# A change to a kernel

A Trainium2 kernel in raw Bass. Each change is traced through the code before it is run; then its result is given, and at the end why.

## The inputs

From the reference program:

~~~python
kernel_name = 'mk_prb_d2_jaxref_r8_79d5a0'
~~~

The reference program's inputs, by name, type and shape:

~~~text
L0_attn_hidden_states: float32 [1, 1024, 512]
L0_attn_Wq: float32 [512, 512]
L0_attn_Wkv: float32 [512, 32]
L0_attn_Wo: float32 [512, 512]
L0_ffn_qweight: int32 [8, 512, 16]
L0_ffn_lut4: float32 [512, 16]
L0_ffn_lut8: float32 [512, 256]
L0_ffn_bias: float32 [512]
L1_attn_wq: float32 [4096, 512]
L1_attn_wk: float32 [1024, 512]
L1_attn_wv: float32 [1024, 512]
L1_attn_wo: float32 [512, 4096]
L1_ffn_gate_w: float32 [1376, 512]
L1_ffn_up_w: float32 [1376, 512]
L1_ffn_down_w: float32 [512, 1376]
L1_ffn_gate_a: float32 [16, 512]
L1_ffn_gate_b: float32 [1376, 16]
L1_ffn_up_a: float32 [16, 512]
L1_ffn_up_b: float32 [1376, 16]
L1_ffn_down_a: float32 [16, 1376]
L1_ffn_down_b: float32 [512, 16]
~~~

## The kernel

This version passes the check below. Parts that the changes do not touch are left out, as marked.

~~~python
from contextlib import ExitStack
import concourse.bass as bass
from concourse import mybir
ALU = mybir.AluOpType
ACT = mybir.ActivationFunctionType
AX = mybir.AxisListType
F32 = mybir.dt.float32
F32R = mybir.dt.float32r
BF16 = mybir.dt.bfloat16
I32 = mybir.dt.int32
P = 128
S, D = 1024, 512
ST, DT, BLK = S // P, D // P, 512
NB = S // BLK
EARLY = 6
EPS = 1e-5
H0, HD0 = 32, 16
HG0 = H0 // 4
AUX, K_ROWS, T_ROWS = 112, 121, 124
QPARTS = (0, 1, 0, 1, 0, 1, 2)
QT = H0 * HD0 // P
NQ = QT * NB
QRING = 4
# ... lines 24 to 30 stand in the diff
FH, RANK = 1376, 16
FT = -(-FH // P)
FLAST = FH - (FT - 1) * P
RS, RROWS = 32, 96
BEGIN = 2 * P
class Count:
    def __init__(self, sem):
        self.sem, self.n = sem, 0
    def inc(self, ins, by=1):
        ins.then_inc(self.sem, by)
        self.n += by
        return self.n
def products(pe, out, left, right, first, last):
    (lh, ll), (rh, rl) = left, right
    pe.matmul(out, lh, rh, start=first, stop=False)
    pe.matmul(out, lh, rl, start=False, stop=False)
    return pe.matmul(out, ll, rh, start=False, stop=last)
def build(nc, a):
    ctx = ExitStack()
    with ctx:
        def sb(name, shape, dt):
            return ctx.enter_context(nc.sbuf_tensor(name, shape, dt))
        keep = {
# ... lines 54 to 56 left out
            "identf": sb("identf", [P, P], F32),
# ... lines 58 to 62 left out
        keep["raw"] = sb("raw2", [P, 6, BLK], F32)
        keep["araw"] = sb("araw", [P, 2 * DT + FT, RANK], F32)
        keep["rot"] = sb("rot", [P, 3 * NB * BLK], F32)
        layer1(nc, a, keep)
        gated(nc, a, keep)
class Norm:
    def __init__(self, nc, ctx, keep, name, xn, bank):
        def sb(n, shape, dt=F32):
            return ctx.enter_context(nc.sbuf_tensor(name + n, shape, dt))
        def sem(n):
            return ctx.enter_context(nc.semaphore(name + n))
        self.x, self.xn, self.bank = keep["resid"], xn, bank
        self.xth, self.xtl, self.identf = keep["xth"], keep["xtl"], keep["identf"]
# ... lines 76 to 78 left out
        self.step = sem("norm_step")
# ... lines 80 to 82 left out
    def vector(self, nc, dve, arrived, meanwhile=lambda: None):
        step = Count(self.step)
        for st in range(ST):
            if arrived:
                arrived(dve, st)
                n = step.inc(nc.vector.bn_stats(self.stats[:, st, :], self.x[:, st, :]))
        for st in range(ST):
            if arrived:
                dve.wait_ge(self.step, st + 1)
            n = step.inc(nc.vector.bn_aggr(self.mv[:, st, :], self.stats[:, st, :]))
# ... lines 93 to 96 left out
        n = step.inc(nc.vector.reciprocal(self.r[:], self.sd[:]))
        dve.wait_ge(self.step, n)
        n = step.inc(nc.vector.tensor_tensor(self.t[:], self.r[:], self.r[:], ALU.mult))
        dve.wait_ge(self.step, n)
        n = step.inc(nc.vector.tensor_tensor(self.t[:], self.t[:], self.veps[:], ALU.mult))
        dve.wait_ge(self.step, n)
        n = step.inc(nc.vector.tensor_scalar(self.t[:], self.t[:], -0.5, 1.5, ALU.mult, ALU.add))
        dve.wait_ge(self.step, n)
        n = step.inc(nc.vector.tensor_tensor(self.rstd[:], self.r[:], self.t[:], ALU.mult))
# ... lines 106 to 118 left out
    def tensor(self, nc, pe, tiles):
        for st in tiles:
            pe.wait_ge(self.xn_ready, st + 1)
            for c in range(DT):
                last = nc.tensor.transpose(self.bank(st)[:, c * P:(c + 1) * P], self.xn[:, st, c * P:(c + 1) * P], self.identf[:])
# ... lines 124 to 134 left out
def interleave(main, side):
    out, at = [], 0
    for i, step in enumerate(main):
        out.append(step)
        want = (i + 1) * len(side) // len(main)
        out += side[at:want]
        at = want
    return out
def layer0(nc, a, keep):
    ctx = ExitStack()
    with ctx:
        def sb(name, shape, dt=F32):
            return ctx.enter_context(nc.sbuf_tensor(name, shape, dt))
        def sem(name):
            return ctx.enter_context(nc.semaphore(name))
        resid, xth, xtl = keep["resid"], keep["xth"], keep["xtl"]
        identf, identb, masku = keep["identf"], keep["identb"], keep["masku"]
        ps = ctx.enter_context(nc.psum_tensor("ps0", [P, 8, 512], F32))
# ... lines 153 to 161 left out
        qstack = sb("qstack", [P, H0, S], BF16)
# ... lines 163 to 167 left out
        negm = sb("negm", [P, 2, H0])
        mrows = sb("mrows", [H0, 3, P], BF16)
        acc_sb, rden = sb("acc_sb", [P, P]), sb("rden", [P, 4])
        biasb = sb("biasb", [P, D])
        mrest = biasb[0:H0, 0:P]
        qw = sb("qw", [P, NPLANE, DT, WORDS], I32)
        lutl = sb("lutl", [P, DT, CODES_L])
# ... lines 175 to 177 left out
        with ExitStack() as early:
            def sbe(name, shape, dt=F32):
                return early.enter_context(nc.sbuf_tensor(name, shape, dt))
            wkv = sbe("wkv", [P, DT, 2 * HD0])
            vrows = sbe("vrows", [P, S])
            wkh, wkl = sbe("wkh", [P, DT, P], F32R), sbe("wkl", [P, DT, P], F32R)
            rest = sbe("rest", [P, 2, BLK])
            kparts = [sbe(f"kpart{i}", [P, S], BF16) for i in range(3)]
            qparts = [sbe(f"qpart{i}", [P, QRING, BLK], BF16) for i in range(3)]
        with ExitStack() as late:
            def sbl(name, shape, dt=F32):
                return late.enter_context(nc.sbuf_tensor(name, shape, dt))
            pt = sbl("pt0", [P, PT0, BLK])
            woh, wol = sbl("woh", [P, DT, D], F32R), sbl("wol", [P, DT, D], F32R)
            atth, attl = sbl("atth", [P, 2, DT, P], F32R), sbl("attl", [P, 2, DT, P], F32R)
        luth = qstack[:, 0:2, :].rearrange("p h s -> p (h s)").bitcast(F32).rearrange("p (c k) -> p c k", c=DT)
# ... lines 194 to 202 left out
        wk_high, wk_low, wq_high, wq_low, wo_high, wo_low = (sem(n) for n in ("wk_high", "wk_low", "wq_high", "wq_low", "wo_high", "wo_low"))
        k_ps, v_ps, q_ps = sem("k_ps"), sem("v_ps"), sem("q_ps")
# ... lines 205 to 210 stand in the diff
        t_filled, exp_done, av_done = sem("t_filled"), sem("exp_done"), sem("av_done")
        acc_copied, acc_turned, norm_step, head_done = (sem(n) for n in ("acc_copied", "acc_turned", "norm_step", "head_done"))
# ... lines 213 to 215 left out
        o_ps, y_ps, xb_ready, t_ready, x1_ready = (sem(n) for n in ("o_ps", "y_ps", "xb_ready", "t_ready", "x1_ready"))
        any_turned, any_step, flag_ready = sem("any_turned"), sem("any_step"), sem("flag_ready")
        rare_step, rare_w, rare_turned, rare_split, rare_y, rare_used = (
            sem(n) for n in ("rare_step", "rare_w", "rare_turned", "rare_split", "rare_y", "rare_used"))
# ... lines 220 to 226 stand in the diff
        def m_bank(t, j):
            return j % m_slots(t) * (4 // m_slots(t))
        TB = (4, 5, 0, 1)
        ACCB, TURNB = 6, 7
        def k_index(b):
            return b * (QT + 1)
        def q_index(n):
            return n + 1 + n // QT
        def q_bank(n):
            return ps[:, 3 + n % 4, :]
        def q_slot(part, n):
            return qparts[part][:, n % QRING, :]
# ... lines 239 to 244 stand in the diff
        def lead(t):
            return min(t + 1, 3 if t >= LATE else 2)
        def place(t, kt, odd):
            return kt % 4 if t >= LATE else (odd * (t + 1) + kt) % 2
        def distance(t, hg, kt):
            return 2 if t < LATE or (isinstance(hg, int) and hg == 0 and kt < 2) else 4
        def groups(eng, t, step):
            step(t, 0, 0, (t, 1, 1))
            with eng.Fori(0, 2) as pair:
                step(t, pair * 2 + 1, 1, (t, pair * 2 + 2, 0))
                step(t, pair * 2 + 2, 0, (t, pair * 2 + 3, 1))
            for hg in range(5, HG0 - 1):
                step(t, hg, hg % 2, (t, hg + 1, 1 - hg % 2))
            step(t, HG0 - 1, 1, (t + 1, 0, 0) if t + 1 < ST else None)
        MORE = 2
        def maxima_beside(t, hg):
            if isinstance(hg, int) and hg >= HG0 - MORE:
                return (t + 2, hg - (HG0 - MORE)) if t + 2 < ST else None
            return (t + 1, hg + MORE) if t + 1 < ST else None
        def turns_maxima(t, hg):
            return isinstance(hg, int) and hg == HG0 - MORE and t + 1 < ST
        @block.sync
        def _(sp):
            for i in range(4):
                sp.dma_start(resid[:, 2 * i:2 * i + 2, :], a["x"].rearrange("(t p) d -> p t d", p=P)[:, 2 * i:2 * i + 2, :]).then_inc(x_in[i], 16)
            sp.dma_start(identf[:], a["identf"]).then_inc(const_in, 16)
# ... lines 271 to 273 left out
            sp.dma_start(wl[:], a["wq0"].rearrange("(c p) n -> p c n", p=P)).then_inc(wq_in, 16)
            sp.dma_start(qw[:], a["qw"].rearrange("l (c p) w -> p l c w", p=P)).then_inc(qw_in, 16)
            sp.dma_start(biasb[:], a["bias"].partition_broadcast(P)).then_inc(bias_in, 16)
# ... lines 277 to 290 stand in the diff
            for t in range(ST):
                sp.wait_ge(m_split, 3 * t + 3)
                if t:
                    sp.wait_ge(m_rows, 48 * t)
# ... lines 295 to 300 stand in the diff
            sp.wait_ge(luth_in, 16)
        @block.tensor
        def _(pe):
            pe.wait_ge(const_in, 48)
            norm.tensor(nc, pe, range(EARLY))
            def project_k(b):
                pe.wait_ge(norm.low_ready, ST // NB * (b + 1))
                for c in range(DT):
                    last = products(pe, bank(b), (wkh[:, c, :], wkl[:, c, :]),
                                    (xth[:, c, b * BLK:(b + 1) * BLK], xtl[:, c, b * BLK:(b + 1) * BLK]), c == 0, c == DT - 1)
                last.then_inc(k_ps, 1)
            def project_q(n):
                qt, b = n % QT, n // QT
# ... lines 314 to 317 left out
                for c in range(DT):
                    last = products(pe, q_bank(n), (wqh[:, c, qt * P:(qt + 1) * P], wql[:, c, qt * P:(qt + 1) * P]),
                                    (xth[:, c, b * BLK:(b + 1) * BLK], xtl[:, c, b * BLK:(b + 1) * BLK]), c == 0, c == DT - 1)
# ... lines 321 to 326 left out
            for n in range(1, QT):
                project_q(n)
            project_k(1)
            for st in range(ST):
                pe.wait_ge(v_rows, st // (ST // NB) + 1)
                last = nc.tensor.transpose(ps[:, 2, st * 32:(st + 1) * 32], vrows[96:128, st * P:(st + 1) * P], identf[96:128, 96:128])
            last.then_inc(v_ps, 1)
            for n in range(QT, NQ):
                project_q(n)
            def m_scores(t, h, j):
                pe.wait_ge(m_free, h + (t * H0 + MCREDIT + 1 - m_slots(t)))
                b0 = m_bank(t, j)
                width = (t + 1) * P
                for c0 in range(0, width, 512):
                    w = min(512, width - c0)
                    diag = c0 + w == width
                    pe.matmul(ps[:, b0 + c0 // 512, 0:w], qstack[0:K_ROWS, h, t * P:(t + 1) * P],
                              kstack[0:K_ROWS, tri(t) + c0:tri(t) + c0 + w], start=True, stop=not diag)
                d = t * P
                last = pe.matmul(ps[:, b0 + d // 512, d % 512:d % 512 + P], identb[:], masku[:], start=False, stop=True)
                last.then_inc(m_filled, 1)
            def m_turn(t):
# ... lines 349 to 356 stand in the diff
                    pe.wait_ge(m_free, H0 * ST + MCREDIT)
                elif not (isinstance(n, int) and n < 2):
                    pe.wait_ge(exp_done, n + 1 - distance(t, hg, kt))
                if t and isinstance(hg, int) and hg == 0 and kt == 0:
                    pe.wait_ge(m_rows, 48 * (t + 1))
                out = ps[:, TB[place(t, kt, odd)], :].rearrange("p (h q) -> p h q", h=4)
                q = qstack[0:T_ROWS, bass.ds(hg * 4, 4), t * P:(t + 1) * P]
# ... lines 364 to 368 left out
            def values(t, hg, kt, odd):
                if kt == 0 and not (t == 0 and isinstance(hg, int) and hg == 0):
                    pe.wait_ge(acc_copied, hg + HG0 * t)
# ... lines 372 to 376 left out
            def unit_group(t, hg, odd, following):
                head = isinstance(hg, int) and hg == 0
# ... lines 379 to 388 left out
                        main.append(ahead.pop(0))
                main += ahead
                beside = maxima_beside(t, hg)
                side = [lambda j=j: m_scores(beside[0], beside[1] * 4 + j, j) for j in range(4)] if beside else []
                turned_here = turns_maxima(t, hg)
                if turned_here:
                    side.insert(min(1, len(side)), lambda: m_turn(t + 1))
                steps, at = [], 0
                for i, s in enumerate(main):
                    while at < len(side) and at * len(main) // len(side) <= i:
                        steps.append(side[at])
                        at += 1
                    steps.append(s)
                if not (t == 0 and head):
                    after = steps.index(side[min(1, len(side) - 1)]) + 1 if turned_here else 3
                    steps.insert(min(after, len(steps) - 1), lambda: turn(t, hg))
                for step in steps:
                    step()
            def turn(t, hg):
                u = hg + (HG0 * t - 1)
# ... lines 409 to 415 stand in the diff
            pe.wait_ge(kq_rest, NB + NQ)
# ... lines 417 to 423 stand in the diff
            for h in range(4 * MORE):
                m_scores(1, h, h % 4)
            pe.wait_ge(mask_ready, 1)
            nc.tensor.transpose(ps[0:1, 4, 0:P], maskf[:], identf[:]).then_inc(any_turned, 1)
            pe.wait_ge(flag_ready, 1)
# ... lines 429 to 437 stand in the diff
            for ot in range(DT):
                for c in range(DT):
                    last = nc.tensor.transpose(ps[:, c, ot * P:(ot + 1) * P], wl[:, ot, c * P:(c + 1) * P], identf[:])
            last.then_inc(wl_turned, 1)
            def turn_att(t):
                pe.wait_ge(head_done, HG0 * ST + 1)
                if t >= 2:
                    pe.wait_ge(att_low, t - 1)
                for c in range(DT):
                    last = nc.tensor.transpose(ps[:, 6 + t % 2, c * P:(c + 1) * P], xn[:, t, c * P:(c + 1) * P], identf[:])
# ... lines 448 to 467 left out
            with pe.If(some > 0):
                pe.wait_ge(rare_w, 1)
                for ot in range(DT):
                    for c in range(DT):
                        last = nc.tensor.transpose(ps[:, c, ot * P:(ot + 1) * P], wl[:, ot, c * P:(c + 1) * P], identf[:])
# ... lines 473 to 482 left out
        def _(act):
            act.wait_ge(wkv_in, 16)
            nc.scalar.activation(wkh[:, :, 0:AUX].rearrange("p c (r d) -> p c r d", r=7),
                                 wkv[:, :, 0:HD0].unsqueeze(2).to_broadcast([P, DT, 7, HD0]), ACT.Copy).then_inc(wk_high, 1)
            nc.scalar.activation(wkh[:, :, AUX:P], wkv[:, :, HD0:2 * HD0], ACT.Copy).then_inc(wk_high, 1)
            norm.scalar_sqrt(nc, act)
            act.wait_ge(wq_in, 16)
            for c in range(DT):
                nc.scalar.activation(wqh[:, c, :].rearrange("p (q d h) -> p q d h", q=QT, d=HD0),
                                     wl[:, c, :].rearrange("p (q h d) -> p q d h", q=QT, d=HD0), ACT.Copy).then_inc(wq_high, 1)
            norm.scalar_high(nc, act)
            def two_parts(src, scale, n, out0, out1):
                nc.scalar.activation(out0, src, ACT.Copy, scale=scale).then_inc(kq_part[0], 1)
                act.wait_ge(kq_rest, n + 1)
                nc.scalar.activation(out1, rest[:, n % 2, :], ACT.Copy).then_inc(kq_part[1], 1)
            def k_parts(b):
                act.wait_ge(k_ps, b + 1)
                cols = slice(b * BLK, (b + 1) * BLK)
                nc.scalar.activation(vrows[96:128, cols], ps[96:128, b, :], ACT.Copy).then_inc(v_rows, 1)
                two_parts(bank(b), 1.0, k_index(b), kparts[0][:, cols], kparts[1][:, cols])
            def q_two_parts(n):
                act.wait_ge(q_ps, n + 1)
                slot_free(act, n)
                two_parts(q_bank(n), HD0 ** -0.5, q_index(n), q_slot(0, n), q_slot(1, n))
            k_parts(0)
            for n in range(QT):
# ... lines 509 to 519 left out
            nc.scalar.activation(vaug[:, :, 0:HD0], ps[:, 2, 0:ST * 32].rearrange("p (t d) -> p t d", t=ST)[:, :, HD0:32],
                                 ACT.Copy).then_inc(v_ready, 1)
            for n in range(QT, NQ):
                q_two_parts(n)
            def exponential(t, hg, kt, odd):
                n = unit(t, hg, kt)
                act.wait_ge(t_filled, n + 1)
                at = place(t, kt, odd)
                if not (isinstance(n, int) and n < 2):
                    act.wait_ge(av_done, n + 1 - distance(t, hg, kt))
                nc.scalar.activation(pt[:, at, :], ps[:, TB[at], :], ACT.Exp).then_inc(exp_done, 1)
            def unit_group(t, hg, odd, following):
# ... lines 532 to 539 left out
                if not (t == 0 and isinstance(hg, int) and hg == 0):
                    act.wait_ge(acc_turned, hg + HG0 * t)
# ... lines 542 to 561 left out
        def _(dve):
            dve.sem_inc(head_done, 1)
            nc.vector.memset(vaug[:], 0.0).then_inc(v_init, 1)
            dve.wait_ge(v_init, 1)
            nc.vector.memset(vaug[:, :, HD0:HD0 + 1], 1.0).then_inc(v_init, 1)
            nc.vector.memset(credit[:, 0:1], 0.0).then_inc(m_free, MCREDIT)
            def split_wkv():
                dve.wait_ge(wk_high, 2)
                nc.vector.tensor_tensor(wkl[:, :, 0:AUX].rearrange("p c (r d) -> p c r d", r=7),
                                        wkv[:, :, 0:HD0].unsqueeze(2).to_broadcast([P, DT, 7, HD0]),
                                        wkh[:, :, 0:AUX].bitcast(F32).rearrange("p c (r d) -> p c r d", r=7), ALU.subtract).then_inc(wk_low, 1)
                nc.vector.tensor_tensor(wkl[:, :, AUX:P], wkv[:, :, HD0:2 * HD0], wkh[:, :, AUX:P].bitcast(F32), ALU.subtract).then_inc(wk_low, 1)
            norm.vector(nc, dve, lambda e, st: e.wait_ge(x_in[st // 2], 16), split_wkv)
            def parts(src, scale, n, part0, part1, part2):
# ... lines 576 to 578 left out
                nc.vector.scalar_tensor_tensor(out=rest[:, n % 2, :], in0=src, scalar=scale, in1=part0,
# ... lines 580 to 588 left out
            def k_parts(b):
                dve.wait_ge(k_ps, b + 1)
                cols = slice(b * BLK, (b + 1) * BLK)
                n = k_index(b)
                parts(bank(b), 1.0, n, *(part[:, cols] for part in kparts))
# ... lines 594 to 596 left out
                for lo, hi in ((0, 32), (32, 64), (64, 96), (96, AUX)):
                    part = KPARTS[lo // HD0]
                    nc.vector.tensor_copy(kstack[lo:hi, whole + b * BLK:whole + (b + 1) * BLK], kparts[part][lo:hi, cols]).then_inc(k_placed, 1)
                dve.wait_ge(k_placed, 8 * b + 4)
                for t in range(4 * b, min(4 * b + 4, ST - 1)):
                    nc.vector.tensor_copy(kstack[0:AUX, tri(t):tri(t + 1)], kstack[0:AUX, whole:whole + (t + 1) * P]).then_inc(k_placed, 1)
            def q_parts(n):
# ... lines 604 to 614 stand in the diff
            bit_count = Count(bit_step)
            bit_count.n = 3
            def bit_op(ins):
                dve.wait_ge(bit_step, bit_count.inc(ins))
# ... lines 619 to 633 left out
            def take_codes(half):
                for i in range(4):
                    bit_op(nc.vector.tensor_scalar(taken[:, :, 4 * i:4 * i + 4].rearrange("p w k -> p k w"), shifted[:, 0, :, :],
                                                   4 * (4 * half + i), 15, ALU.logical_shift_right, ALU.bitwise_and))
                bit_op(nc.vector.tensor_copy(idx[:].rearrange("p (w j) -> p w j", j=32)[:, :, 16 * half:16 * half + 16], taken))
# ... lines 639 to 650 left out
            astep = Count(any_step)
            astep.inc(nc.vector.tensor_scalar(masks[:], enorm[:], EST_T, None, ALU.is_gt))
            dve.wait_ge(any_step, 1)
            nc.vector.tensor_reduce(maskf[:], masks[:], AX.X, ALU.max).then_inc(mask_ready, 1)
            def head_max(t, h, j):
                n = h + t * H0
                dve.wait_ge(m_filled, n + 1)
                width = (t + 1) * P
                nc.vector.tensor_reduce(negm[:, t % 2, bass.ds(h, 1)], ps[:, m_bank(t, j):m_bank(t, j) + 4 // m_slots(t), :].rearrange("p b c -> p (b c)")[:, 0:width],
                                        AX.X, ALU.max, negate=True).then_inc(m_free, 1)
            def maxima(t, hg, js=range(4)):
                for j in js:
                    head_max(t, hg * 4 + j, j)
            def split_max(t):
# ... lines 665 to 671 stand in the diff
                dve.wait_ge(any_step, 2 + t)
                nc.vector.tensor_copy(mrows[:, 1, :], mrest).then_inc(m_split, 1)
                dve.wait_ge(m_split, 3 * t + 2)
                nc.vector.tensor_tensor(mrows[:, 2, :], mrest, mrows[:, 1, :], ALU.subtract).then_inc(m_split, 1)
            def normalise(t, hg):
                u = hg + (HG0 * t - 1)
                dve.wait_ge(acc_turned, u + 1)
                src = ps[:, TURNB, 0:P].rearrange("p (h d) -> p h d", h=4)
                nc.vector.reciprocal(rden[:], src[:, :, HD0]).then_inc(norm_step, 1)
                dve.wait_ge(norm_step, u + 1)
                if isinstance(hg, int) and hg == 0:
                    dst = xn[:, t - 1, (H0 - 4) * HD0:H0 * HD0]
                else:
                    dst = xn[:, t, bass.ds(hg * 64 - 64, 64)]
                nc.vector.tensor_tensor(dst.rearrange("p (h d) -> p h d", h=4), src[:, :, 0:HD0],
                                        rden[:].unsqueeze(2).to_broadcast([P, 4, HD0]), ALU.mult).then_inc(head_done, 1)
            dve.wait_ge(xb_ready, ST)
            with dve.Fori(0, HG0) as hg:
                maxima(0, hg)
            split_max(0)
            for hg in range(MORE):
                maxima(1, hg)
            dve.wait_ge(any_turned, 1)
            nc.vector.tensor_reduce(flag[:], ps[0:1, 4, 0:P], AX.X, ALU.max).then_inc(flag_ready, 1)
            def group(t, hg):
                beside = maxima_beside(t, hg)
                if beside:
                    maxima(*beside, (0,))
                if turns_maxima(t, hg):
                    split_max(t + 1)
                if beside:
                    maxima(*beside, (1, 2, 3))
                if t or not (isinstance(hg, int) and hg == 0):
                    normalise(t, hg)
            for hg in range(HG0):
                group(0, hg)
                code_steps(hg)
            for t in range(1, ST):
                if t == DT:
                    dve.wait_ge(wo_low, DT)
# ... lines 712 to 714 left out
                for hg in range(5, HG0):
# ... lines 716 to 740 left out
            with dve.If(some > 0):
                step = Count(rare_step)
                dve.wait_ge(luth_in, 16)
                dve.wait_ge(x1_ready, ST)
                def chained(ins):
                    dve.wait_ge(rare_step, step.inc(ins))
                for level in range(NPLANE):
                    for j in range(32):
                        n = step.inc(nc.vector.tensor_scalar(rbits[:, j:DT * D:32], qw[:, level, :, :].rearrange("p c w -> p (c w)"),
# ... lines 750 to 785 left out
        def _(pool):
            for c in range(DT):
                pool.wait_ge(wq_high, c + 1)
                nc.gpsimd.tensor_tensor(wql[:, c, :].rearrange("p (q d h) -> p q d h", q=QT, d=HD0),
                                        wl[:, c, :].rearrange("p (q h d) -> p q d h", q=QT, d=HD0),
                                        wqh[:, c, :].bitcast(F32).rearrange("p (q d h) -> p q d h", q=QT, d=HD0), ALU.subtract).then_inc(wq_low, 1)
            pool.wait_ge(wq_low, DT)
            nc.gpsimd.memset(wl[:], 0.0).then_inc(wl_step, 1)
            pool.wait_ge(bias_in, 16)
# ... lines 795 to 800 stand in the diff
                        k = DT * c + ot
                        pool.wait_ge(wl_step, k + 1)
                        nc.gpsimd.tensor_scalar(onehot[:], idx[:, ot * D:(ot + 1) * D], float(c), lutl[:, ot, c:c + 1],
                                                ALU.is_equal, ALU.mult).then_inc(hot_made, 1)
                        pool.wait_ge(hot_made, k + 1)
                        nc.gpsimd.tensor_tensor(wl[:, ot, :], wl[:, ot, :], onehot[:], ALU.add).then_inc(wl_step, 1)
# ... lines 807 to 817 stand in the diff
PT_RING, W_RING, RAW_RING = 4, 3, 2
AHEAD = 3
NPAIR, NUNIT, NHEADS = len(PAIRS), len(UNITS), 2 * len(PAIRS)
NCHUNK, NFILL = 2 + G1, NB * (2 + G1)
ROT_STEPS = 4 + 9
NTOK = len(PAIRS) // 2
def group_steps(more):
    turns = [("turn", u) for u in range(NUNIT)]
    main = [[] for _ in PAIRS]
    for u, (j, k) in enumerate(UNITS):
# ... lines 828 to 831 left out
    for j in range(NPAIR):
        side = []
        if j + AHEAD < NPAIR:
            side += [("qk", 2 * (j + AHEAD)), ("qk", 2 * (j + AHEAD) + 1)]
        q, r = divmod(j, 4)
        if r == 0 and q:
            side.insert(0, ("out", 2 * q - 2))
            side.insert(2, ("out", 2 * q - 1))
        if more and 4 <= j < 4 + W_RING:
            side.append(("w", j - 4))
        if more and j >= NPAIR - 2:
            half = NFILL // 2
            for f in range((j - NPAIR + 2) * half, (j - NPAIR + 3) * half):
                side.append(("proj", f))
                if f % NB == NB - 1 and f // NB + W_RING < NCHUNK:
                    side.append(("w", f // NB + W_RING))
        out += interleave(main[j], side)
# ... lines 849 to 860 left out
BANK_KINDS = ("turn", "vturn", "out")
# ... lines 862 to 864 left out
class Place:
    def __init__(self, steps):
        self.fill, self.split = {}, {}
        fills = [s for s in steps if s[0] in BANK_KINDS]
        self.fills = fills
        n = 0
        for i, s in enumerate(fills):
# ... lines 872 to 875 left out
def layer1(nc, a, keep):
    ctx = ExitStack()
    with ctx:
        def sb(name, shape, dt=F32):
            return ctx.enter_context(nc.sbuf_tensor(name, shape, dt))
        def sem(name):
            return ctx.enter_context(nc.semaphore(name))
        resid, xth, xtl = keep["resid"], keep["xth"], keep["xtl"]
        identf, identb, masku = keep["identf"], keep["identb"], keep["masku"]
        ps = ctx.enter_context(nc.psum_tensor("ps1", [P, 8, 512], F32))
# ... lines 886 to 891 left out
        wh, wl = sb("wh", [P, W_RING, BLK], F32R), sb("wl1", [P, W_RING, BLK], F32R)
        woh, wol = sb("woh1", [P, G1, D], F32R), sb("wol1", [P, G1, D], F32R)
        raw = sb("raw", [P, RAW_RING, BLK])
        cos, sin = (keep["raw"][:, 2 * i:2 * i + 2, :].rearrange("p b c -> p (b c)") for i in range(2))
        kscale, tscale = sb("kscale", [P, P]), sb("tscale", [P, P])
        negm, rowsum, rinv = sb("negm1", [P, NHEADS]), sb("rowsum", [P, NHEADS]), sb("rinv", [P, NHEADS])
# ... lines 898 to 900 left out
        with ExitStack() as late:
            def sbl(name, shape, dt=F32):
                return late.enter_context(nc.sbuf_tensor(name, shape, dt))
            plong, pshort = sbl("plong", [P, 2, 2, S]), sbl("pshort", [P, 2, 2, BLK])
            ptnh, ptnl = sbl("ptnh", [P, PT_RING, BLK], F32R), sbl("ptnl", [P, PT_RING, BLK], F32R)
            oth, otl = sbl("oth", [P, 2, G1, P], F32R), sbl("otl", [P, 2, G1, P], F32R)
        rota, rotb, vt = (keep["rot"][:, i * NB * BLK:(i + 1) * NB * BLK].rearrange("p (b c) -> p b c", b=NB) for i in range(3))
# ... lines 908 to 919 left out
        first, more, final = first_steps(), group_steps(True), group_steps(False)
        place_first, place_more, place_final = Place(first), Place(more), Place(final)
# ... lines 922 to 933 left out
        def place_of(g):
            return (place_first if g < 0 else place_final) if isinstance(g, int) else place_more
        def bank_of(s, g):
            return 4 + place_of(g).fill[s] % 2
        def walk(eng, step, lag=0, late_step=None, before_last=lambda: None):
            def go(steps, g):
                for i, s in enumerate(steps):
                    step(s, g)
                    if late_step and i >= lag:
                        late_step(steps[i - lag], g)
                if late_step:
                    for s in steps[max(0, len(steps) - lag):]:
                        late_step(s, g)
            go(first, -1)
            with eng.Fori(0, KV1 - 1) as g:
# ... lines 949 to 951 left out
        def fill_count(s, g):
            if isinstance(g, int) and g < 0:
                return place_first.fill[s]
            return g * GFILL + (SPLIT_FIRST + place_of(g).fill[s])
        def split_count(s, g):
            if isinstance(g, int) and g < 0:
                return place_first.split[s]
            return g * SPLIT_GROUP + (SPLIT_FIRST + place_of(g).split[s])
        def free_probabilities(eng, n, g):
            j = n // 2
            if j >= 4:
                u = max(i for i, (jj, _) in enumerate(UNITS) if jj == j - 4)
                eng.wait_ge(bank_filled, fill_count(("turn", u), g) + 1)
        @block.sync
        def _(sp):
            def load(c, g, k):
                r = k % RAW_RING
                src = a["w1"][g, c] if c < NCHUNK else a["wo1"][g, c - NCHUNK]
                sp.dma_start(raw[:, r, :], src).then_inc(raw_in[r], 16)
# ... lines 971 to 1000 left out
            for r in range(3):
                for which, name in enumerate(("gate", "up")):
# ... lines 1003 to 1007 left out
        def _(pe):
            norm.tensor(nc, pe, range(EARLY))
            def proj(f, g):
                c, b = divmod(f, NB)
                if isinstance(g, int) and g == 0 and f == 1:
                    norm.tensor(nc, pe, range(EARLY, ST))
                    pe.wait_ge(norm.low_ready, ST)
                if f < 4:
                    if isinstance(g, int) and g == 0:
# ... lines 1017 to 1028 left out
                for d in range(DT):
                    w = (wh[:, c % W_RING, d * P:(d + 1) * P], wl[:, c % W_RING, d * P:(d + 1) * P])
                    last = products(pe, bank(f % 4), w, (xth[:, d, b * BLK:(b + 1) * BLK], xtl[:, d, b * BLK:(b + 1) * BLK]),
                                    d == 0, d == DT - 1)
                last.then_inc(proj_filled, 1)
            def qk(n, g):
# ... lines 1035 to 1046 left out
                for c0 in range(0, width, BLK):
                    w = max(2 * P, min(BLK, width - c0))
                    k = (k0h[:, 0:w], k0l[:, 0:w]) if t == 0 else (kth[:, c0:c0 + w], ktl[:, c0:c0 + w])
                    products(pe, out[:, c0:c0 + w], q, k, True, c0 + BLK < width)
                pe.matmul(out[:, t * P:(t + 1) * P], identb[:], masku[:], start=False, stop=True).then_inc(qk_filled, 1)
            def bank_free(s, g):
                if isinstance(g, int) and g < 0:
# ... lines 1054 to 1061 left out
            def turn(u, g):
                j, k = UNITS[u]
                t = PAIRS[j][0]
                bank_free(("turn", u), g)
                pe.wait_ge(p_ready, g * NPAIR + (j + 1))
                b = bank_of(("turn", u), g)
                for kk in range(k, min(k + 2, t + 1)):
                    for i in range(2):
                        last = nc.tensor.transpose(ps[:, b, (2 * (kk - k) + i) * P:(2 * (kk - k) + i + 1) * P],
                                                   pbuf(2 * j + i)[:, kk * P:(kk + 1) * P], identf[:])
                last.then_inc(bank_filled, 1)
            def av(u, g):
# ... lines 1074 to 1077 left out
                pe.wait_ge(low_ready, split_count(("turn", u), g) + 1)
# ... lines 1079 to 1092 left out
            def vturn(v, g):
# ... lines 1094 to 1096 left out
                for i in range(4):
                    last = nc.tensor.transpose(ps[:, b, i * P:(i + 1) * P], vt[:, v, i * P:(i + 1) * P], identf[:])
                last.then_inc(bank_filled, 1)
            def step(s, g):
# ... lines 1101 to 1107 left out
                elif kind == "turn":
                    turn(i, g)
# ... lines 1110 to 1118 left out
        def _(act):
            norm.scalar_sqrt(nc, act)
            norm.scalar_high(nc, act)
            def step(s, g):
# ... lines 1123 to 1127 left out
                elif kind in ("turn", "vturn"):
                    act.wait_ge(bank_filled, fill_count(s, g) + 1)
                    if kind == "turn":
# ... lines 1131 to 1151 left out
            def late_step(s, g):
                kind, n = s
                if kind in ("qk", "qknext"):
# ... lines 1155 to 1158 left out
                    src = qk_banks(n)[:, 0:(t + 1) * P] if t else pbuf(n)
                    if t:
                        free_probabilities(act, n, gg)
                    nc.scalar.activation(pbuf(n), src, ACT.Exp, bias=negm[:, n:n + 1], accum_out=rowsum[:, n:n + 1]).then_inc(exp_ready, 1)
            walk(act, step, 2, late_step)
        @block.vector
        def _(dve):
# ... lines 1166 to 1173 left out
            def rope(f, g):
# ... lines 1175 to 1178 left out
                if r >= 2 or not isinstance(gg, int):
                    dve.wait_ge(kq_ready, gg * 10 + (r - 1))
                cols = slice(f % NB * BLK, (f % NB + 1) * BLK)
                src = bank(f % 4)
                nc.vector.scalar_tensor_tensor(out=rota[:, r % 2, :], in0=src, scalar=c, in1=cos[:, cols], op0=ALU.mult, op1=ALU.mult)
# ... lines 1184 to 1189 left out
            def step(s, g):
# ... lines 1191 to 1193 left out
                elif kind in ("qk", "qknext"):
# ... lines 1195 to 1197 left out
                    if t:
                        nc.vector.tensor_reduce(negm[:, i:i + 1], qk_banks(i)[:, 0:(t + 1) * P], AX.X, ALU.max, negate=True).then_inc(max_ready, 1)
                    else:
                        free_probabilities(dve, i, gg)
                        nc.vector.tensor_tensor(pbuf(i), qk_banks(i)[:, 0:P], tscale[:], ALU.mult).then_inc(max_step, 1)
                        dve.wait_ge(max_step, gg * 4 + FIRST_TILE.index(i) + 1)
                        nc.vector.tensor_reduce(negm[:, i:i + 1], pbuf(i), AX.X, ALU.max, negate=True).then_inc(max_ready, 1)
# ... lines 1205 to 1237 left out
        def _(pool):
            def split(src, high, low, n):
                pool.sem_inc(waited, 1)
                nc.gpsimd.tensor_scalar(high, src, 1.0, 1.0, ALU.mult, ALU.mult).then_inc(w_high, 1)
                pool.wait_ge(w_high, n)
                nc.gpsimd.tensor_tensor(low, src, high.bitcast(F32), ALU.subtract).then_inc(w_split, 1)
            def rotated(f, gg):
# ... lines 1245 to 1254 left out
                cols = slice(f % NB * BLK, (f % NB + 1) * BLK)
# ... lines 1256 to 1295 left out
def load_chunk(sp, a, raw, j, par, which, n, arrived):
    k = 3 * par + which
    if which < 2:
        name = "gate" if which == 0 else "up"
        src = a[name + "_last"] if n < P else a[name + "_main"][j]
        sp.dma_start(raw[:, k, 0:DT * n], src).then_inc(arrived, 16)
    else:
        src = a["down_main"][j] if n == P else a["down_last"]
        sp.dma_start(raw[0:n, k, :], src).then_inc(arrived, 16)
def gated(nc, a, keep):
    ctx = ExitStack()
    with ctx:
        def sb(name, shape, dt=F32):
            return ctx.enter_context(nc.sbuf_tensor(name, shape, dt))
        def sem(name):
            return ctx.enter_context(nc.semaphore(name))
        resid, xth, xtl = keep["resid"], keep["xth"], keep["xtl"]
        ps = ctx.enter_context(nc.psum_tensor("ps2", [P, 8, 512], F32))
# ... lines 1314 to 1317 left out
        araw, identf = keep["araw"], keep["identf"]
# ... lines 1319 to 1451 left out
        def _(act):
# ... lines 1453 to 1473 left out
            def hidden(j):
                n, par = rows(j), j % 2
                for b in range(NB):
# ... lines 1477 to 1479 left out
                    nc.scalar.activation(hidh[0:n, par, b * BLK:(b + 1) * BLK], hid[0:n, b, :], ACT.Copy).then_inc(hid_high, 1)
# ... lines 1481 to 1500 left out
        def _(dve):
# ... lines 1502 to 1507 left out
            def split_a(i):
                bank, c0, c1 = A_TILES[i]
                dve.wait_ge(a_high, i + 1)
                part = sta[RS:2 * RS, c0 * P:c1 * P]
                nc.vector.tensor_tensor(part, ps[RS:2 * RS, bank, 0:(c1 - c0) * P], part.bitcast(F32), ALU.subtract).then_inc(a_low, 1)
# ... lines 1513 to 1555 left out
        def _(pool):
# ... lines 1557 to 1566 left out
            def hidden(j):
                n, par = rows(j), j % 2
                for b in range(NB):
                    pool.wait_ge(hid_high, 2 * j + (b + 1))
                    cols = slice(b * BLK, (b + 1) * BLK)
                    nc.gpsimd.tensor_tensor(hidl[0:n, par, cols], hid[0:n, b, :], hidh[0:n, par, cols].bitcast(F32), ALU.subtract).then_inc(hid_low, 1)
# ... lines 1573 to 1655 left out
~~~

## The check

Each version is built for the chip and then run in the instruction-level simulator with its race detector on. The run must end, and the outputs must be finite and agree with the reference within bounds. A version can fail by a data race, a semaphore race, a deadlock, NaN or inf, wrong values, a read of memory that it has not written, or a refusal by the build. The simulator fills memory that was never written with NaN and refuses most reads of bytes that still belong to an earlier tile.

## Change 1, to the kernel above

~~~diff
--- before.py
+++ after.py
@@ -24,7 +24,7 @@
 KPARTS = (0, 0, 1, 1, 2, 2, 0)
 PT0 = 4
 NPLANE, WORDS, CODES_L, CODES_H = 8, 16, 16, 256
-NIBBLES = 8
+EARLY_CODES = 4
 EST_T = 64.0
 H1, KV1, HD1 = 32, 8, 128
 G1 = H1 // KV1
@@ -205,6 +205,7 @@
         kq_part = [sem(f"kq_part{i}") for i in range(3)]
         kq_rest = sem("kq_rest")
         v_rows, v_ready, v_init = sem("v_rows"), sem("v_ready"), sem("v_init")
+        q_copied = [sem("q_copied_dve"), sem("q_copied_pool")]
         k_placed, q_placed = sem("k_placed"), [sem(f"q_placed{n}") for n in range(NQ)]
         m_filled, m_free = sem("m_filled"), sem("m_free")
         m_turned, m_split, m_rows = sem("m_turned"), sem("m_split"), sem("m_rows")
@@ -220,7 +221,8 @@
         luth_in = sem("luth_in")
         block = ctx.enter_context(nc.Block())
         K_PLACES = 4 * NB + ST - 1
-        Q_PLACED = 16 * len(QPARTS)
+        BANDS = (0, 1, 6)
+        Q_PLACED = 16 * len(BANDS)
         MCREDIT = 4
         def m_slots(t):
             return 4 if (t + 1) * P <= BLK else 2
@@ -239,6 +241,14 @@
         def slot_free(eng, n):
             if n >= QRING:
                 eng.wait_ge(q_placed[n - QRING], Q_PLACED)
+        def pair_copy(n, copy):
+            cols = (slice(8 * (n % QT), 8 * (n % QT) + 8), slice(n // QT * BLK, (n // QT + 1) * BLK))
+            return qstack[32 * copy:32 * copy + 32, cols[0], cols[1]], qstack[0:32, cols[0], cols[1]]
+        def stacked(eng, n):
+            eng.wait_ge(q_placed[n], Q_PLACED)
+            eng.wait_ge(q_copied[0], DVE_COPIES[n])
+            eng.wait_ge(q_copied[1], POOL_COPIES[n])
+        DVE_COPIES, POOL_COPIES = (1, 2, 3, 5) + (5,) * QT, (1, 2, 3, 3) + tuple(range(5, 5 + 2 * QT, 2))
         def unit(t, hg, kt):
             return hg * (t + 1) + (HG0 * t * (t + 1) // 2 + kt)
         LATE = ST - 1
@@ -277,14 +287,15 @@
             sp.dma_start(qstack[AUX:K_ROWS, :, :], a["qaux"]).then_inc(aux_in, 16)
             sp.dma_start(kstack[AUX:T_ROWS, :], a["kaux"]).then_inc(aux_in, 16)
             sp.dma_start(lutl[:], a["lut4"].rearrange("(c p) k -> p c k", p=P)).then_inc(lut_in, 16)
-            for n in range(NQ):
+            def place_q(n):
                 qt, b = n % QT, n // QT
                 for part in range(3):
                     sp.wait_ge(kq_part[part], q_index(n) + 1)
-                    for r, taken in enumerate(QPARTS):
-                        if taken == part:
-                            sp.dma_start(qstack[HD0 * r:HD0 * (r + 1), 8 * qt:8 * qt + 8, b * BLK:(b + 1) * BLK],
-                                         q_slot(part, n)).then_inc(q_placed[n], 16)
+                    r = BANDS[part]
+                    sp.dma_start(qstack[HD0 * r:HD0 * (r + 1), 8 * qt:8 * qt + 8, b * BLK:(b + 1) * BLK],
+                                 q_slot(part, n)).then_inc(q_placed[n], 16)
+            for n in range(QT):
+                place_q(n)
             def load_wo():
                 sp.wait_ge(idx_ready, 1)
                 sp.dma_start(woraw, a["wo0"].rearrange("(c p) n -> p c n", p=P)).then_inc(wo_in, 16)
@@ -295,6 +306,8 @@
                 for i in range(3):
                     sp.dma_start(qstack[K_ROWS + i:K_ROWS + i + 1, :, t * P:(t + 1) * P], mrows[:, i, :]).then_inc(m_rows, 16)
                 if t == 0:
+                    for n in range(QT, NQ):
+                        place_q(n)
                     load_wo()
             sp.wait_ge(head_done, HG0 * ST + 1)
             sp.dma_start(luth, a["lut8"].rearrange("(c p) k -> p c k", p=P)).then_inc(luth_in, 16)
@@ -349,8 +362,7 @@
                 pe.wait_ge(m_free, H0 * (t + 1) + MCREDIT)
                 if t:
                     pe.wait_ge(m_split, 3 * t)
-                    pe.wait_ge(head_done, HG0 * t - MORE)
-                nc.tensor.transpose(ps[0:H0, TURNB, 0:P], negm[:, t % 2, :], identf[:]).then_inc(m_turned, 1)
+                nc.tensor.transpose(ps[0:H0, TURNB, P:2 * P], negm[:, t % 2, :], identf[:]).then_inc(m_turned, 1)
             def t_scores(t, hg, kt, odd):
                 n = unit(t, hg, kt)
                 if t == LATE and isinstance(hg, int) and hg == 0 and kt in (2, 3):
@@ -409,7 +421,6 @@
                 pe.wait_ge(acc_copied, u + 1)
                 if not (isinstance(u, int) and u == 0):
                     pe.wait_ge(head_done, u + 1)
-                pe.wait_ge(m_split, 3 * min(t + (2 if isinstance(hg, int) and hg >= HG0 - MORE else 1), ST))
                 nc.tensor.transpose(ps[:, TURNB, 0:P], acc_sb[:], identf[:]).then_inc(acc_turned, 1)
             pe.wait_ge(aux_in, 32)
             pe.wait_ge(k_placed, K_PLACES)
@@ -417,7 +428,7 @@
             pe.wait_ge(v_ready, 1)
             for hg in range(HG0):
                 if hg % 2 == 0:
-                    pe.wait_ge(q_placed[hg // 2], Q_PLACED)
+                    stacked(pe, hg // 2)
                 for j in range(4):
                     m_scores(0, hg * 4 + j, j)
             m_turn(0)
@@ -429,9 +440,9 @@
             pe.wait_ge(m_rows, 48)
             t_scores(0, 0, 0, 0)
             for t in range(ST):
-                if t == 1:
+                if t == 2:
                     for n in range(QT, NQ):
-                        pe.wait_ge(q_placed[n], Q_PLACED)
+                        stacked(pe, n)
                 groups(pe, t, unit_group)
             turn(ST, 0)
             pe.wait_ge(wl_step, 1 + CODES_L * DT)
@@ -604,11 +615,22 @@
                 dve.wait_ge(q_ps, n + 1)
                 slot_free(dve, n)
                 parts(q_bank(n), HD0 ** -0.5, q_index(n), *(q_slot(part, n) for part in range(3)))
+            def copy_pair(n, copy):
+                dve.wait_ge(q_placed[n], Q_PLACED)
+                nc.vector.tensor_copy(*pair_copy(n, copy)).then_inc(q_copied[0], 1)
             k_parts(0)
-            for n in range(QT):
-                q_parts(n)
+            q_parts(0)
+            q_parts(1)
+            q_parts(2)
+            copy_pair(0, 1)
+            q_parts(3)
+            copy_pair(1, 1)
             k_parts(1)
-            for n in range(QT, NQ):
+            copy_pair(2, 1)
+            q_parts(4)
+            copy_pair(3, 1)
+            copy_pair(3, 2)
+            for n in range(QT + 1, NQ):
                 q_parts(n)
             shifted = bits[:, 0:16 * DT * WORDS].rearrange("p (l k w) -> p l k w", l=4, k=4)
             taken = bits[:, 16 * DT * WORDS:32 * DT * WORDS].rearrange("p (w j) -> p w j", j=16)
@@ -665,7 +687,7 @@
                 dve.wait_ge(m_turned, t + 1)
                 if t:
                     dve.wait_ge(m_rows, 48 * t)
-                src = ps[0:H0, TURNB, 0:P]
+                src = ps[0:H0, TURNB, P:2 * P]
                 nc.vector.tensor_copy(mrows[:, 0, :], src).then_inc(m_split, 1)
                 dve.wait_ge(m_split, 3 * t + 1)
                 nc.vector.tensor_tensor(mrest, src, mrows[:, 0, :], ALU.subtract).then_inc(any_step, 1)
@@ -795,6 +817,16 @@
             for st in range(ST):
                 pool.wait_ge(norm.xn_ready, st + 1)
                 nc.gpsimd.tensor_tensor(resid[:, st, :], resid[:, st, :], biasb[:], ALU.add).then_inc(xb_ready, 1)
+            copied = Count(q_copied[1])
+            def copy_pair(n, copy):
+                pool.wait_ge(q_placed[n], Q_PLACED)
+                pool.wait_ge(q_copied[1], copied.inc(nc.gpsimd.tensor_copy(*pair_copy(n, copy))))
+            pool.wait_ge(xb_ready, ST)
+            for n in range(QT - 1):
+                copy_pair(n, 2)
+            for n in range(QT, NQ):
+                for copy in (1, 2):
+                    copy_pair(n, copy)
             def codes(c0, c1):
                 for c in range(c0, c1):
                     for ot in range(DT):
@@ -807,11 +839,11 @@
             pool.wait_ge(lut_in, 16)
             pool.wait_ge(esq_ready, ST)
             pool.wait_ge(idx_ready, 1)
-            codes(0, CODES_L // 2)
+            codes(0, EARLY_CODES)
             for c in range(DT):
                 pool.wait_ge(wo_high, c + 1)
                 nc.gpsimd.tensor_tensor(wol[:, c, :], woraw[:, c, :], woh[:, c, :].bitcast(F32), ALU.subtract).then_inc(wo_low, 1)
-            codes(CODES_L // 2, CODES_L)
+            codes(EARLY_CODES, CODES_L)
 QUADS = ((7, 0), (5, 2), (6, 1), (4, 3))
 PAIRS = [(t, p) for a, b in QUADS for t, p in ((a, 0), (b, 0), (a, 1), (b, 1))]
 UNITS = [(j, k) for j, (t, _) in enumerate(PAIRS) for k in range(0, t + 1, 2)]
~~~

### Trace

1. Hunks in order:
   - `NIBBLES` goes; `EARLY_CODES = 4` arrives.
   - New semaphores `q_copied[0]` (DVE) and `q_copied[1]` (Pool).
   - `BANDS = (0, 1, 6)`, so `Q_PLACED` drops from 112 to 48.
   - New helpers `pair_copy` and `stacked`, with their count tables.
   - SP: `place_q(n)` issues three DMAs. n = 0..3 go early; n = 4..7 go after the t = 0 `mrows` DMAs.
   - PE `m_turn`: output moves to `ps[0:H0, TURNB, P:2 * P]`, and the `head_done` wait is removed.
   - PE `turn`: the `m_split` wait is removed.
   - PE: `stacked` replaces the `q_placed` waits, and the second set moves from t = 1 to t = 2.
   - DVE: `copy_pair` calls are mixed into `q_parts`; `split_max` reads columns P:2P.
   - Pool: copies are added before the codes, and the codes split becomes 4/12.

2. Does `qstack` receive the same contents? `QPARTS = (0,1,0,1,0,1,2)` used bands of 16 rows. Now part 0 goes to rows 0–15, part 1 to 16–31 and part 2 to 96–111. Copy 1 fills rows 32–63 and copy 2 fills 64–95 from 0–31. The seven bands come out as 0,1,0,1,0,1,2, unchanged. `qaux` starts at row 112, so nothing overlaps.

3. Do the counts agree? DVE copies run (0,1), (1,1), (2,1), (3,1), (3,2), giving values 1..5; `DVE_COPIES` is 1,2,3,5 and then 5. Pool does copy 2 for n = 0..2 (1..3), then two copies each for 4..7, ending at 5,7,9,11; `POOL_COPIES` is 1,2,3,3,5,7,9,11. Every pair is covered when `stacked` returns. Three DMAs of 16 give 48, and every waiter wants the full 48, so a partial DMA count cannot satisfy one.

4. Are the copies legal? Each is bf16, SBUF to SBUF, on 32 partitions starting at 0, 32 or 64, with one input. No instruction has two SBUF inputs in different quadrants. Pool touches no PSUM. Each Pool copy waits for its own increment, so no unfinished output is read by another Pool core.

5. Does DVE hang early? After `q_parts(2)`, `copy_pair(0, 1)` wants `q_placed[0]` at 48. Those DMAs need `kq_part` values for q 0 only, already produced by ACT and by DVE's `q_parts(0)`. `q_parts(4)` comes before `copy_pair(3, 1)`. It needs `q_ps` 5, reached after `project_k(1)` and the v transposes; the DVE and ACT sides of `k_parts(1)` precede it. Its slot needs `q_placed[0]`, already met. The `k_index`/`q_index` order k0, q0..q3, k1, q4 is kept.

6. Does deferring n = 4..7 on SP cause a cycle? `place_q(4)` sits behind `m_split >= 3`, which comes from DVE `split_max(0)`, after `m_turn(0)`, after `m_scores(0, …)`, after `stacked(0..3)`. Those need Pool values 1,2,3,3 only, produced before Pool blocks on `q_placed[4]`. `xb_ready` also comes earlier. Slots for n = 4..7 need placements 0..3 only. `load_wo` then waits for `idx_ready`, which the DVE's t = 0 code steps must supply; `split_max(1)` needs only `m_rows` 48. No cycle appears in the printed lines.

7. Is the t = 2 wait early enough? Groups 4..7 fill columns 512–1023, so score tiles t = 4..7. During t = 1, `maxima_beside` gives tile 2 for hg 0..5 and tile 3 for hg 6, 7; `following` reaches tile 2. All lie below column 512. During t = 2, tile 4 appears at hg 6, after `stacked`. It is early enough.

8. Do late buffers overwrite unread `qparts`? Early bytes: `wkv` 512, `vrows` 4096, `wkh`/`wkl` 4096, `rest` 4096, `kparts` 6144, so `qparts` starts at 18944 and ends at 31232. If late buffers reuse that range, `pt` ends at 8192, `woh` at 16384, `wol` at 24576, `attl` at 32768. `wol` overlaps. Pool writes `wol` only after its `copy_pair(4..7)` waited for every second-round placement, and the earlier round is ordered through `slot_free`. `atth` and `attl` come after the heads. `woraw`'s place is left out.

9. Codes: `codes(0, 4)` then `codes(4, 16)` still run k = 0..63 through `wl_step`. Other uses of `NIBBLES` cannot be seen.

10. Now bank 7. By bytes, `m_turn` and `turn` are disjoint: columns 128–255 against 0–127. `m_turn` still waits `m_split, 3 * t`, and `turn` still waits `head_done, u + 1`, so each is ordered against the readers of its own columns. The bank is shared, though, as is quadrant 0. The Trainium skill's PSUM page says a TensorE write and a VectorE read of one bank and quadrant collide even at disjoint columns; the guard must be by bank and quadrant.

11. First removed wait. Before, `m_turn(t+1)` waited for `head_done >= 8(t+1) - 2 = 8t + 6`. `head_done` starts at 1 and `normalise(t, 5)` is normalisation number 8t + 5, so the value 8t + 6 means that read of bank 7 is finished. What remains is `m_free, H0 * (t + 2) + MCREDIT` in terms of t, met by the last `head_max` of group (t, 5). DVE then runs `normalise(t, 5)`: `reciprocal` and `tensor_tensor` on `ps[:, TURNB, 0:P]`. Can PE run `m_turn(t+1)` meanwhile? Its position in `unit_group(t, 6)` is after one `m_scores`, whose wait is on `m_free` as well. The `turn(t, 6)` carrying the `head_done` wait comes after it. No printed line closes this gap.

12. Second removed wait. With `turned_here`, `side` is [score j0, `m_turn`, j1, j2, j3], and `after` puts `turn(t, 6)` directly behind `m_turn(t+1)`. At t = 0, u = 5: it waits `acc_copied` 6 and `head_done` 6, the latter reached at `normalise(0, 5)`. DVE `group(0, 6)` runs `maxima(…, (0,))`, then `split_max(1)`, whose `tensor_copy` and `subtract` read `ps[0:H0, TURNB, P:2 * P]`, and only later `normalise(0, 6)`. So PE may write bank 7 as soon as `m_turn` is issued, while DVE reads bank 7 quadrant 0. The old `m_split >= 3 * min(t + 2, ST)` = 6 ordered exactly this. It repeats at t = 0..6, hg = 6.

13. Is another order hidden there? `acc_copied` is an ACT count of the `ACCB` copy; its printed companion wait is on `acc_turned`, not on `split_max`. `head_done` precedes `split_max` on DVE. Neither orders the pair.

14. Weighing: placement, copies, counts and queue order hold. The two bank-7 pairs have lost their orders. The `split_max(t+1)` / `turn(t, 6)` pair is the likelier to meet in time, since the write follows the transpose that starts the read. No byte is overwritten, so values would hold if only byte overlap counted; with bank conflicts counted as races, the forecast is a data race on bank 7, first met around `unit_group(0, 6)`.

Verdict before the run: it fails with a data race (chance of passing: 27 in 100).

### Result

The version failed with a data race.

~~~text
PsumBankConflict: PSUM bank conflict (core 0): PE WRITE(ps0) and the earlier DVE READ(ps0) both use PSUM bank 7, partitions 0-31, and nothing orders them: the earlier instruction is DVE instruction #181 and engine PE is only synchronized with DVE instructions through #180.
Prior Instruction I-6243 : DVE Reciprocal wait:S[acc_turned]>=5 out=[dt.float32@rden_set:[[4, 128], [1, 4]]] in=[dt.float32@ps0_set+3600:[[4096, 128], [32, 4]]]  update:S[norm_step]++1
Current Instruction I-714 :  PE Matmult wait:S[m_split]>=3 out=[dt.float32@ps0_set+3712:[[4096, 32], [1, 128]]] in=[dt.float32@identf_set:[[128, 128], [1, 128]], dt.float32@negm_set+32:[[64, 128], [1, 32]]] start_tensor_calc=True stop_tensor_calc=True is_transpose=True tile_size=(128, 32) tile_position=(0, 0)  update:S[m_turned]++1
~~~

## Trying a fix

Step 11 found it: PE `Matmult` I-714 is `m_turn(1)`; DVE `Reciprocal` I-6243, `acc_turned` 5, is `normalise(0, 5)`, on bank 7. The repair can restore its `head_done` wait, and the `m_split` wait in `turn` for step 12's reverse pair; separate columns cannot replace either order.

~~~diff
--- before.py
+++ after.py
@@ -363,4 +363,5 @@
                 if t:
                     pe.wait_ge(m_split, 3 * t)
+                    pe.wait_ge(head_done, HG0 * t - MORE)
                 nc.tensor.transpose(ps[0:H0, TURNB, P:2 * P], negm[:, t % 2, :], identf[:]).then_inc(m_turned, 1)
             def t_scores(t, hg, kt, odd):
@@ -422,4 +423,5 @@
                 if not (isinstance(u, int) and u == 0):
                     pe.wait_ge(head_done, u + 1)
+                pe.wait_ge(m_split, 3 * min(t + (2 if isinstance(hg, int) and hg >= HG0 - MORE else 1), ST))
                 nc.tensor.transpose(ps[:, TURNB, 0:P], acc_sb[:], identf[:]).then_inc(acc_turned, 1)
             pe.wait_ge(aux_in, 32)
~~~

For `m_turn(1)`, `head_done` 6 covers both reads of `normalise(0, 5)`; for `turn(0, 6)`, `m_split` 6 covers all of `split_max(1)`. Neither wait needs a later PE step, and `split_max(1)` needs only the `m_rows` 48 issued before `place_q(4)`, so no cycle is expected. The main risk is a hidden overlap between the deferred reads of `qparts` and a buffer whose placement is left out, such as `woraw`. A pass is likelier than not. Chance of passing: 77 in 100.

The patched version passed the check.

The run confirms that both restored waits hold without a deadlock or a second fault, though no run tested either alone; the patched version was not run on a chip. The patch cures the fault. It gives up the dropping of the two waits, and the move to `P:2 * P` then saves no order. The placement, the copies and the codes split stay. The forecast's doubt about `woraw` was a guess at left-out lines; no fault came of it.

## Why change 1 failed

The PSUM page of the Trainium skill gives the rule: two engines must be kept apart by bank and 32-partition quadrant, not by column. Before the change, the `head_done` wait in `m_turn` and the `m_split` wait in `turn` did this. A chip would be harmed where the two accesses overlap in time: the page reports `PSUM_COLLISION` and wrong data for the reader.

The trace in hindsight. The forecast was right. Steps 10 and 11 decided it.

Step 14's "likelier to meet in time", said of the `split_max(t+1)` / `turn(t, 6)` pair, is not settled: the message reports a missing order, not a meeting in time, and it names step 11's pair, whose write PE issues first.

Step 12's "`side` is [score j0, `m_turn`, j1, j2, j3]" fails at t = 6: `t + 2 < ST` is false there, so `side` holds `m_turn` alone. The hazard still repeats at t = 6, because `turn(6, 6)` is placed directly behind `m_turn(7)`. Step 11's "after one `m_scores`" fails there too.

Step 12's second fault was never reported by a run, since the first run stopped earlier and the patched version orders that pair. The doubts of steps 5 to 9 that rest on left-out lines brought no fault: the patched version keeps those parts of the change and passed.

To carry over. When a change moves a PSUM tile to other columns of the same bank and drops waits on that ground, check each dropped wait against every other-engine access to that bank and quadrant, since disjoint columns still conflict.
